# Reordered start-up loads and selection matmuls, earlier and split MLP layers, and a last sample pair finished in two 128-sample halves

A Trainium2 kernel in raw Bass, reviewed for correctness before it was run.

## The reference

~~~python
import numpy as np
import jax
import jax.numpy as jnp
def _softmax(x, axis=-1):
    return jax.nn.softmax(x, axis=axis)
def _gelu(x):
    return jax.nn.gelu(x, approximate=True)
def _silu(x):
    return jax.nn.silu(x)
def _sigmoid(x):
    return jax.nn.sigmoid(x)
def _layernorm(x, axis=-1, eps=1e-05):
    m = jnp.mean(x, axis=axis, keepdims=True)
    v = jnp.var(x, axis=axis, keepdims=True)
    return (x - m) / jnp.sqrt(v + eps)
def _scatter_add(tgt, idx, src, axis=0):
    return tgt.at[idx].add(src)
def _segment_sum(src, seg, n):
    return jax.ops.segment_sum(src, seg, n)
kernel_name = 'mk_dlrm_tower_d1_rec_r8_e66ad3'
def setup_inputs(seed: int=0):
    np.random.seed(seed)
    _w = jnp.asarray
    def _rec_inputs():
        import jax
        import jax.numpy as jnp
        _tk = jax.random.key(seed)
        ids = jnp.stack([jax.random.randint(jax.random.fold_in(_tk, 200 + f), (2048,), 0, v, jnp.int32) for f, v in enumerate([12500, 1250, 1250, 1250, 1000, 1000, 1250, 12500, 12500, 125000, 12500, 1000, 1250, 1000, 12500, 12500, 1000, 1250, 1000, 12500, 1000, 1250, 1000, 1000, 12500, 1250])], axis=1)
        tbl_0 = 0.05 * jax.random.normal(jax.random.fold_in(_tk, 500 + 0), (12500, 128), jnp.float32)
        tbl_1 = 0.05 * jax.random.normal(jax.random.fold_in(_tk, 500 + 1), (1250, 128), jnp.float32)
        tbl_2 = 0.05 * jax.random.normal(jax.random.fold_in(_tk, 500 + 2), (1250, 128), jnp.float32)
        tbl_3 = 0.05 * jax.random.normal(jax.random.fold_in(_tk, 500 + 3), (1250, 128), jnp.float32)
        tbl_4 = 0.05 * jax.random.normal(jax.random.fold_in(_tk, 500 + 4), (1000, 128), jnp.float32)
        tbl_5 = 0.05 * jax.random.normal(jax.random.fold_in(_tk, 500 + 5), (1000, 128), jnp.float32)
        tbl_6 = 0.05 * jax.random.normal(jax.random.fold_in(_tk, 500 + 6), (1250, 128), jnp.float32)
        tbl_7 = 0.05 * jax.random.normal(jax.random.fold_in(_tk, 500 + 7), (12500, 128), jnp.float32)
        tbl_8 = 0.05 * jax.random.normal(jax.random.fold_in(_tk, 500 + 8), (12500, 128), jnp.float32)
        tbl_9 = 0.05 * jax.random.normal(jax.random.fold_in(_tk, 500 + 9), (125000, 128), jnp.float32)
        tbl_10 = 0.05 * jax.random.normal(jax.random.fold_in(_tk, 500 + 10), (12500, 128), jnp.float32)
        tbl_11 = 0.05 * jax.random.normal(jax.random.fold_in(_tk, 500 + 11), (1000, 128), jnp.float32)
        tbl_12 = 0.05 * jax.random.normal(jax.random.fold_in(_tk, 500 + 12), (1250, 128), jnp.float32)
        tbl_13 = 0.05 * jax.random.normal(jax.random.fold_in(_tk, 500 + 13), (1000, 128), jnp.float32)
        tbl_14 = 0.05 * jax.random.normal(jax.random.fold_in(_tk, 500 + 14), (12500, 128), jnp.float32)
        tbl_15 = 0.05 * jax.random.normal(jax.random.fold_in(_tk, 500 + 15), (12500, 128), jnp.float32)
        tbl_16 = 0.05 * jax.random.normal(jax.random.fold_in(_tk, 500 + 16), (1000, 128), jnp.float32)
        tbl_17 = 0.05 * jax.random.normal(jax.random.fold_in(_tk, 500 + 17), (1250, 128), jnp.float32)
        tbl_18 = 0.05 * jax.random.normal(jax.random.fold_in(_tk, 500 + 18), (1000, 128), jnp.float32)
        tbl_19 = 0.05 * jax.random.normal(jax.random.fold_in(_tk, 500 + 19), (12500, 128), jnp.float32)
        tbl_20 = 0.05 * jax.random.normal(jax.random.fold_in(_tk, 500 + 20), (1000, 128), jnp.float32)
        tbl_21 = 0.05 * jax.random.normal(jax.random.fold_in(_tk, 500 + 21), (1250, 128), jnp.float32)
        tbl_22 = 0.05 * jax.random.normal(jax.random.fold_in(_tk, 500 + 22), (1000, 128), jnp.float32)
        tbl_23 = 0.05 * jax.random.normal(jax.random.fold_in(_tk, 500 + 23), (1000, 128), jnp.float32)
        tbl_24 = 0.05 * jax.random.normal(jax.random.fold_in(_tk, 500 + 24), (12500, 128), jnp.float32)
        tbl_25 = 0.05 * jax.random.normal(jax.random.fold_in(_tk, 500 + 25), (1250, 128), jnp.float32)
        _rk = jax.random.fold_in(_tk, 7)
        r_dense_features = -0.000520686 + 1.00062 * jax.random.normal(jax.random.fold_in(_rk, 101), (2048, 128), jnp.float32)
        W_top1 = 0.0405887 * jax.random.normal(jax.random.fold_in(_tk, 801), (607, 512), jnp.float32)
        W_top2 = 0.0441942 * jax.random.normal(jax.random.fold_in(_tk, 802), (512, 256), jnp.float32)
        W_top3 = 0.0625 * jax.random.normal(jax.random.fold_in(_tk, 803), (256, 1), jnp.float32)
        b_top1 = jnp.zeros((512,), jnp.float32)
        b_top2 = jnp.zeros((256,), jnp.float32)
        return (r_dense_features, ids, tbl_0, tbl_1, tbl_2, tbl_3, tbl_4, tbl_5, tbl_6, tbl_7, tbl_8, tbl_9, tbl_10, tbl_11, tbl_12, tbl_13, tbl_14, tbl_15, tbl_16, tbl_17, tbl_18, tbl_19, tbl_20, tbl_21, tbl_22, tbl_23, tbl_24, tbl_25, W_top1, b_top1, W_top2, b_top2, W_top3)
    r_dense_features, ids, tbl_0, tbl_1, tbl_2, tbl_3, tbl_4, tbl_5, tbl_6, tbl_7, tbl_8, tbl_9, tbl_10, tbl_11, tbl_12, tbl_13, tbl_14, tbl_15, tbl_16, tbl_17, tbl_18, tbl_19, tbl_20, tbl_21, tbl_22, tbl_23, tbl_24, tbl_25, W_top1, b_top1, W_top2, b_top2, W_top3 = _rec_inputs()
    def _L0_rec_setup():
        import jax, jax.numpy as jnp
        import numpy as np
        F = 26
        B, D = (2048, 128)
        _IU0, _IU1 = np.triu_indices(F + 1, k=1)
        _IU0 = jnp.asarray(_IU0)
        _IU1 = jnp.asarray(_IU1)
        key = jax.random.key(seed)
        k1, k2 = jax.random.split(key)
        dense_features = jax.random.normal(k1, (B, D), dtype=jnp.float32)
        sparse_features = jax.random.normal(k2, (B, F, D), dtype=jnp.float32)
        return {'dense_features': dense_features, 'sparse_features': sparse_features}
    _L0_rec_all = _L0_rec_setup()
    _L0_rec_in = {k: v for k, v in _L0_rec_all.items() if k in ()}
    del _L0_rec_all
    return {'r_dense_features': r_dense_features, 'ids': ids, 'tbl_0': tbl_0, 'tbl_1': tbl_1, 'tbl_2': tbl_2, 'tbl_3': tbl_3, 'tbl_4': tbl_4, 'tbl_5': tbl_5, 'tbl_6': tbl_6, 'tbl_7': tbl_7, 'tbl_8': tbl_8, 'tbl_9': tbl_9, 'tbl_10': tbl_10, 'tbl_11': tbl_11, 'tbl_12': tbl_12, 'tbl_13': tbl_13, 'tbl_14': tbl_14, 'tbl_15': tbl_15, 'tbl_16': tbl_16, 'tbl_17': tbl_17, 'tbl_18': tbl_18, 'tbl_19': tbl_19, 'tbl_20': tbl_20, 'tbl_21': tbl_21, 'tbl_22': tbl_22, 'tbl_23': tbl_23, 'tbl_24': tbl_24, 'tbl_25': tbl_25, 'W_top1': W_top1, 'b_top1': b_top1, 'W_top2': W_top2, 'b_top2': b_top2, 'W_top3': W_top3}
def reference(r_dense_features, ids, tbl_0, tbl_1, tbl_2, tbl_3, tbl_4, tbl_5, tbl_6, tbl_7, tbl_8, tbl_9, tbl_10, tbl_11, tbl_12, tbl_13, tbl_14, tbl_15, tbl_16, tbl_17, tbl_18, tbl_19, tbl_20, tbl_21, tbl_22, tbl_23, tbl_24, tbl_25, W_top1, b_top1, W_top2, b_top2, W_top3):
    import jax
    import jax.numpy as jnp
    def _L0_rec_ref(dense_features, sparse_features):
        import jax, jax.numpy as jnp
        import numpy as np
        F = 26
        B, D = (2048, 128)
        _IU0, _IU1 = np.triu_indices(F + 1, k=1)
        _IU0 = jnp.asarray(_IU0)
        _IU1 = jnp.asarray(_IU1)
        combined = jnp.concatenate([dense_features[:, None, :], sparse_features], axis=1)
        interactions = jnp.einsum('bfd,bgd->bfg', combined, combined)
        interactions_flat = interactions[:, _IU0, _IU1]
        return jnp.concatenate([dense_features, interactions_flat], axis=1)
    e = jnp.stack([tbl_0[ids[:, 0]], tbl_1[ids[:, 1]], tbl_2[ids[:, 2]], tbl_3[ids[:, 3]], tbl_4[ids[:, 4]], tbl_5[ids[:, 5]], tbl_6[ids[:, 6]], tbl_7[ids[:, 7]], tbl_8[ids[:, 8]], tbl_9[ids[:, 9]], tbl_10[ids[:, 10]], tbl_11[ids[:, 11]], tbl_12[ids[:, 12]], tbl_13[ids[:, 13]], tbl_14[ids[:, 14]], tbl_15[ids[:, 15]], tbl_16[ids[:, 16]], tbl_17[ids[:, 17]], tbl_18[ids[:, 18]], tbl_19[ids[:, 19]], tbl_20[ids[:, 20]], tbl_21[ids[:, 21]], tbl_22[ids[:, 22]], tbl_23[ids[:, 23]], tbl_24[ids[:, 24]], tbl_25[ids[:, 25]]], axis=1)
    z = _L0_rec_ref(r_dense_features, e)
    z = z.reshape(z.shape[0], -1)
    h = jnp.concatenate([z, r_dense_features], axis=1)
    h = jnp.maximum(h @ W_top1 + b_top1, 0.0)
    h = jnp.maximum(h @ W_top2 + b_top2, 0.0)
    y = h @ W_top3
    return y
_drawn_inputs = setup_inputs
def setup_inputs(seed=0):
    import zlib
    import numpy as np
    out = dict(_drawn_inputs(seed))
    spreads = {'b_top1': (0.0, 0.1), 'b_top2': (0.0, 0.1)}
    factors = {}
    for name, (base, spread) in spreads.items():
        noise = np.random.default_rng([zlib.crc32(name.encode()), seed]).standard_normal(out[name].shape)
        drawn = base * np.exp(spread * noise) if base else spread * noise
        out[name] = jnp.asarray(drawn.astype(out[name].dtype))
    for name, factor in factors.items():
        out[name] = (out[name] * factor).astype(out[name].dtype)
    return out
~~~

## The kernel before

This version passed the check below.

~~~python
from contextlib import ExitStack
import concourse.bass as bass
from concourse import mybir
F32 = mybir.dt.float32
I32 = mybir.dt.int32
U32 = mybir.dt.uint32
F32R = mybir.dt.float32r
ALU = mybir.AluOpType
ACT = mybir.ActivationFunctionType
B, D, F = 2048, 128, 26
C = F + 1
T = 128
PAIR = 2 * T
NP = B // PAIR
N1, N2 = 512, 256
QUAD = 4
GS = T // 4
BLK = 4 * C
GB = 4
NG = GS // GB
HALF = C // 2
RPC = 9
KP = RPC * HALF
NCH = C * HALF // KP
M1, M2 = N1 // 128, N2 // 128
SEL_FIRST, SEL = 8, 6
VS = 1000
VC = -(-VS // 128)
VR = VS - 128 * (VC - 1)
STAGES = BLK * GS // (VC * D)
RING = 3
NGATHER = F - SEL
HIGH = -(1 << 12)
def feature_order(sizes):
    last = [n for n in range(F) if sizes[n] == VS][-SEL_FIRST:]
    return [n for n in range(F) if n not in last] + last
def pair_rows():
    rows = [(C + 1) * p + k for p in range(C - 1) for k in range(1, HALF + 1)]
    return rows + [(C + 1) * p + HALF + 1 for p in range(HALF)]
PIECES = ((slice(0, 128), slice(0, VC - 1)), (slice(0, VR), slice(VC - 1, VC)))
def selected(first):
    return SEL_FIRST if first else SEL
def quads(first):
    n = F - selected(first)
    return [range(k, min(k + QUAD, n)) for k in range(0, n, QUAD)]
NQ0, NQ = len(quads(True)), len(quads(False))
def quads_before(i, a):
    if isinstance(i, int) and i == 0:
        return NQ0 * a
    return (2 * i + a) * NQ + 2 * (NQ0 - NQ)
def selected_before(i):
    if isinstance(i, int) and i == 0:
        return 0
    return i * SEL + SEL_FIRST - SEL
def program(nc, x_t, ids, ids_t, tables, w_dense, w_pairs, b1, w2, b2, w3, out):
    ctx = ExitStack()
    with ctx:
        def sb(name, shape, dt=F32):
            return ctx.enter_context(nc.sbuf_tensor(name, shape, dt))
        def ps(name):
            return ctx.enter_context(nc.psum_tensor(name, [128, 512], F32))
        def sem(name):
            return ctx.enter_context(nc.semaphore(name))
        square = nc.dram_tensor("square", (C * C, PAIR), F32, kind="Internal").ap()
        ident = sb("ident", [128, 128])
        index = [sb(f"index{a}", [T, F], I32) for a in range(2)]
        rows = [sb(f"rows{a}", [T, NGATHER, D]) for a in range(2)]
        feats = [sb(f"feats{a}", [D, GS, 4, C]) for a in range(2)]
        prods = [sb(f"prods{a}", [128, BLK, GS]) for a in range(2)]
        piece = [prods[n].rearrange("p c g -> p (c g)")[:, k * VC * D:(k + 1) * VC * D]
                 .rearrange("p (c d) -> p c d", c=VC) for n in range(2) for k in range(STAGES)]
        raw, masked = piece[:STAGES], piece[STAGES:]
        pairs = sb("pairs", [KP, NCH, PAIR])
        ids_all = sb("ids_all", [128, SEL_FIRST, PAIR], I32)
        row_of = sb("row_of", [128, VC], I32)
        onehot = [sb(f"onehot{k}", [128, VC, PAIR], F32R) for k in range(RING)]
        high = [sb(f"high{k}", [128, VC, D], F32R) for k in range(SEL_FIRST)]
        low = [sb(f"low{k}", [128, VC, D], F32R) for k in range(SEL_FIRST)]
        dense = sb("dense", [D, B])
        h1 = sb("h1", [128, M1, PAIR])
        h2 = sb("h2", [128, M2, PAIR])
        wdense = sb("wdense", [D, 2, N1])
        wpairs = sb("wpairs", [KP, NCH, N1])
        w2s = sb("w2s", [128, M1, N2])
        w3s = sb("w3s", [128, M2])
        b1s = sb("b1s", [128, M1])
        b2s = sb("b2s", [128, M2])
        y = sb("y", [1, PAIR])
        p_turn = [ps(f"p_turn{k}") for k in range(2)]
        p_gram = [ps(f"p_gram{k}") for k in range(2)]
        p_sel = [ps(f"p_sel{k}") for k in range(2)]
        p_mlp = [ps(f"p_mlp{k}") for k in range(2)]
        s_zero = sem("s_zero")
        s_ident = sem("s_ident")
        s_row_of = sem("s_row_of")
        s_dense = sem("s_dense")
        s_weights = sem("s_weights")
        s_wdense = sem("s_wdense")
        s_table = [sem(f"s_table{k}") for k in range(SEL_FIRST)]
        s_masked = sem("s_masked")
        s_high = sem("s_high")
        s_low = sem("s_low")
        s_index = [sem(f"s_index{a}") for a in range(2)]
        s_rows = [[sem(f"s_rows{a}_{q}") for q in range(max(NQ, NQ0))] for a in range(2)]
        s_turned = sem("s_turned")
        s_feats = sem("s_feats")
        s_fdense = sem("s_fdense")
        s_ids_all = sem("s_ids_all")
        s_onehot = sem("s_onehot")
        s_sel = sem("s_sel")
        s_fsel = sem("s_fsel")
        s_gram = sem("s_gram")
        s_prods = sem("s_prods")
        s_stored = [sem(f"s_stored{a}") for a in range(2)]
        s_pairs = sem("s_pairs")
        s_h1 = sem("s_h1")
        s_h1r = sem("s_h1r")
        s_h2 = sem("s_h2")
        s_h2r = sem("s_h2r")
        s_y = sem("s_y")
        s_yr = sem("s_yr")
        s_out = sem("s_out")
        s_passed = sem("s_passed")
        block = ctx.enter_context(nc.Block())
        @block.sync
        def _(sp):
            def load_index(i, a):
                sp.dma_start(index[a][:, :], ids[bass.ds((2 * i + a) * T, T), :]).then_inc(s_index[a], 16)
            def load_ids_all(i, first=False):
                n = selected(first)
                src = ids_t[F - n:F, bass.ds(i * PAIR, PAIR)]
                src = src.rearrange("(o f) s -> o f s", o=1).to_broadcast([128, n, PAIR])
                sp.dma_start(ids_all[:, SEL_FIRST - n:SEL_FIRST, :], src).then_inc(s_ids_all, 16)
            for a in range(2):
                load_index(0, a)
            load_ids_all(0, first=True)
            for k in range(SEL_FIRST):
                t = tables[F - SEL_FIRST + k]
                whole = 128 * (VC - 1)
                if k >= STAGES:
                    sp.wait_ge(s_low, 2 * (k - STAGES + 1))
                sp.dma_start(raw[k % STAGES][:, 0:VC - 1, :], t[0:whole, :].rearrange("(c p) d -> p c d", p=128))\
                  .then_inc(s_table[k], 16)
                sp.dma_start(raw[k % STAGES][0:VR, VC - 1, :], t[whole:VS, :]).then_inc(s_table[k], 16)
                if k == 0:
                    sp.dma_start(dense[:, :], x_t).then_inc(s_dense, 16)
                if k == STAGES - 1:
                    sp.dma_start(wdense[:, :, :], w_dense.rearrange("a d n -> d a n")).then_inc(s_weights, 16)
                    sp.dma_start(wpairs[:, :, :], w_pairs.rearrange("c p n -> p c n")).then_inc(s_weights, 16)
                    sp.dma_start(w2s[:, :, :], w2.rearrange("(k p) n -> p k n", p=128)).then_inc(s_weights, 16)
                    sp.dma_start(w3s[:, :], w3).then_inc(s_weights, 16)
                    sp.dma_start(b1s[:, :], b1).then_inc(s_weights, 16)
                    sp.dma_start(b2s[:, :], b2).then_inc(s_weights, 16)
            def store(i, a, first=False):
                sp.wait_ge(s_prods, (2 * i + a + 1) * NG)
                sp.sem_inc(s_passed, 1)
                if a == 0 and not first:
                    sp.wait_ge(s_pairs, 64 * i)
                for j in range(4):
                    dst = square.rearrange("(f g) s -> f g s", g=C)
                    lo = a * T + j * GS
                    own = slice(C * j, C * j + C)
                    sp.dma_start(dst[:, :, lo:lo + GS], prods[a][own, own, :]).then_inc(s_stored[a], 16)
            def read_back(i, first=False):
                for a in range(2):
                    sp.wait_ge(s_stored[a], 64 * i + 64)
                    sp.sem_inc(s_passed, 1)
                if not first:
                    sp.wait_ge(s_h1, M1 * i)
                for c in range(NCH):
                    n = min(RPC, C - 1 - c * RPC)
                    src = bass.AP(square.tensor, ((C + 1) * RPC * c + 1) * PAIR,
                                  [[(C + 1) * PAIR, n], [PAIR, HALF], [1, PAIR]])
                    sp.dma_start(pairs[0:n * HALF, c, :], src).then_inc(s_pairs, 16)
                src = bass.AP(square.tensor, (HALF + 1) * PAIR, [[(C + 1) * PAIR, HALF], [1, PAIR]])
                sp.dma_start(pairs[KP - HALF:KP, NCH - 1, :], src).then_inc(s_pairs, 16)
            def result(i):
                sp.wait_ge(s_yr, i + 1)
                sp.sem_inc(s_passed, 1)
                sp.dma_start(out[:, bass.ds(i * PAIR, PAIR)], y[:, :]).then_inc(s_out, 16)
            def pair(i, first=False, second=False, last=False):
                if not first:
                    store(i - 1, 1, first=second)
                    read_back(i - 1, first=second)
                if not last:
                    sp.wait_ge(s_turned, quads_before(i, 1))
                    sp.sem_inc(s_passed, 1)
                    load_index(i + 1, 0)
                    sp.wait_ge(s_onehot, selected_before(i + 1))
                    sp.sem_inc(s_passed, 1)
                    load_ids_all(i + 1)
                store(i, 0, first=first)
                if not last:
                    sp.wait_ge(s_turned, quads_before(i + 1, 0))
                    sp.sem_inc(s_passed, 1)
                    load_index(i + 1, 1)
                if not first:
                    result(i - 1)
            pair(0, first=True)
            pair(1, second=True)
            with sp.Fori(2, NP - 1) as i:
                pair(i)
            pair(NP - 1, last=True)
            store(NP - 1, 1)
            read_back(NP - 1)
            result(NP - 1)
            sp.wait_ge(s_out, 16 * NP)
        @block.gpsimd
        def _(pool):
            def pair(i, first=False):
                for a in range(2):
                    pool.wait_ge(s_index[a], 16 * (i + 1))
                    pool.sem_inc(s_passed, 1)
                    for q, quad in enumerate(quads(first)):
                        if not first:
                            n = min(q + 1, NQ0) if isinstance(i, int) and i == 1 else q + 1
                            pool.wait_ge(s_turned, quads_before(i - 1, a) + n)
                            pool.sem_inc(s_passed, 1)
                        for f in quad:
                            pool.indirect_dma_start(
                                out=rows[a][:, f, :], out_offset=None, in_=tables[f],
                                in_offset=bass.IndirectOffsetOnAxis(
                                    ap=index[a][:, f:f + 1].bitcast(U32), axis=0),
                            ).then_inc(s_rows[a][q], 16)
            pool.iota(row_of[:, :], pattern=[[128, VC]], base=0, channel_multiplier=1).then_inc(s_row_of, 1)
            pool.wait_ge(s_zero, 1)
            pool.affine_select(out=ident[:, :], in_=ident[:, :], compare_op=ALU.not_equal, fill=1.0,
                               base=0, pattern=[[-1, 128]], channel_multiplier=1).then_inc(s_ident, 1)
            pair(0, first=True)
            pair(1)
            with pool.Fori(2, NP) as i:
                pair(i)
        @block.tensor
        def _(pe):
            def turn(i, a, q, first=False):
                n = quads_before(i, a) + q
                quad = quads(first)[q]
                landed = 16 * len(quad)
                if not first:
                    landed = landed * i + (16 * len(quads(True)[q]) if q < NQ0 else 0)
                pe.wait_ge(s_rows[a][q], landed)
                if not (first and a == 0 and q < 2):
                    pe.wait_ge(s_feats, n - 1)
                nq = NQ0 if first else NQ
                for k, f in enumerate(quad):
                    mm = pe.transpose(p_turn[(nq * a + q) % 2][:, k * T:k * T + T], rows[a][:, f, :],
                                      ident[:, :])
                mm.then_inc(s_turned, 1)
            def select(i, k, first=False):
                m = selected(first)
                n = selected_before(i) + k
                t = SEL_FIRST - m + k
                pe.wait_ge(s_onehot, n + 1)
                if first:
                    pe.wait_ge(s_high, 2 * (t + 1))
                    pe.wait_ge(s_low, 2 * (t + 1))
                if not (first and k < 2):
                    pe.wait_ge(s_fsel, n - 1 if (m % 2 == 0 or k >= 2) else n)
                for c in range(VC):
                    r = 128 if c < VC - 1 else VR
                    hot = onehot[k % RING][0:r, c, :]
                    for part in (high, low):
                        mm = pe.matmul(p_sel[k % 2][:, 0:PAIR], part[t][0:r, c, :], hot,
                                       start=(c == 0 and part is high),
                                       stop=(c == VC - 1 and part is low))
                mm.then_inc(s_sel, 1)
            def gram(i, a, banks):
                t = 2 * i + a
                if banks[0] == 0:
                    pe.wait_ge(s_feats, quads_before(i, a + 1) if a == 0 else quads_before(i + 1, 0))
                    pe.wait_ge(s_fsel, selected_before(i + 1))
                    pe.wait_ge(s_fdense, t + 1)
                for b in banks:
                    n = NG * t + b
                    if not (isinstance(n, int) and n < 2):
                        pe.wait_ge(s_prods, n - 1)
                    for k in range(GB):
                        group = feats[a][:, GB * b + k, :, :].rearrange("d j f -> d (j f)")
                        mm = pe.matmul(p_gram[b % 2][0:BLK, BLK * k:BLK * k + BLK], group, group,
                                       start=True, stop=True)
                    mm.then_inc(s_gram, 1)
            def layer1(i, first=False):
                for m in range(M1):
                    if m >= 2:
                        pe.wait_ge(s_h1r, M1 * i + m - 1)
                    elif m == 0 and not first:
                        pe.wait_ge(s_yr, i)
                    cols = slice(128 * m, 128 * m + 128)
                    o = p_mlp[m % 2][:, 0:PAIR]
                    pe.matmul(o, wdense[:, 0, cols], dense[:, bass.ds(i * PAIR, PAIR)], start=True, stop=False)
                    if m == 0:
                        pe.wait_ge(s_pairs, 64 * (i + 1))
                    for c in range(NCH):
                        mm = pe.matmul(o, wpairs[:, c, cols], pairs[:, c, :], start=False,
                                       stop=(c == NCH - 1))
                    mm.then_inc(s_h1, 1)
            def layers23(i):
                pe.wait_ge(s_h1r, M1 * (i + 1))
                for m in range(M2):
                    for k in range(M1):
                        mm = pe.matmul(p_mlp[m % 2][:, 0:PAIR], w2s[:, k, 128 * m:128 * m + 128], h1[:, k, :],
                                       start=(k == 0), stop=(k == M1 - 1))
                    mm.then_inc(s_h2, 1)
                pe.wait_ge(s_h2r, M2 * (i + 1))
                for k in range(M2):
                    mm = pe.matmul(p_mlp[0][0:1, 0:PAIR], w3s[:, k:k + 1], h2[:, k, :], start=(k == 0),
                                   stop=(k == M2 - 1))
                mm.then_inc(s_y, 1)
            def pair(i, first=False, second=False):
                n = selected(first)
                nq = NQ0 if first else NQ
                for q in range(nq):
                    turn(i, 0, q, first)
                    if q < 2 and not first:
                        gram(i - 1, 1, range(4 * q, 4 * q + 4))
                    if q >= 2:
                        for k in range((q - 2) * n // (nq - 2), (q - 1) * n // (nq - 2)):
                            select(i, k, first)
                for q in range(nq):
                    turn(i, 1, q, first)
                    if q < 2:
                        gram(i, 0, range(4 * q, 4 * q + 4))
                    if q == 2 and not first:
                        layer1(i - 1, first=second)
                    if q == 3 and not first:
                        layers23(i - 1)
            pe.wait_ge(s_ident, 1)
            pair(0, first=True)
            pe.wait_ge(s_weights, 96)
            pe.wait_ge(s_wdense, 1)
            pe.wait_ge(s_dense, 16)
            pair(1, second=True)
            with pe.Fori(2, NP) as i:
                pair(i)
            gram(NP - 1, 1, range(NG))
            layer1(NP - 1)
            layers23(NP - 1)
        @block.scalar
        def _(act):
            def keep(i, a, q, first=False):
                quad = quads(first)[q]
                nq = NQ0 if first else NQ
                act.wait_ge(s_turned, quads_before(i, a) + q + 1)
                dst = feats[a][:, :, :, 1 + quad[0]:1 + quad[-1] + 1].rearrange("d g j f -> d f j g")
                src = p_turn[(nq * a + q) % 2][:, 0:len(quad) * T].rearrange("d (f j g) -> d f j g", j=4, g=GS)
                nc.scalar.activation(dst, src, ACT.Copy).then_inc(s_feats, 1)
            def high_bits(k):
                for n, (p, c) in enumerate(PIECES):
                    act.wait_ge(s_masked, 2 * k + n + 1)
                    nc.scalar.activation(high[k][p, c, :], masked[k % STAGES][p, c, :], ACT.Copy)\
                      .then_inc(s_high, 1)
            def keep_dense(i, a):
                src = dense[:, bass.ds((2 * i + a) * T, T)].rearrange("d (j g) -> d j g", j=4)
                nc.scalar.activation(feats[a][:, :, :, 0].rearrange("d g j -> d j g"), src,
                                     ACT.Copy).then_inc(s_fdense, 1)
            def keep_selected(i, k, first=False):
                m = selected(first)
                f = C - m + k
                if k == 0 and not first:
                    act.wait_ge(s_gram, NG * 2 * i)
                act.wait_ge(s_sel, selected_before(i) + k + 1)
                for a in range(2):
                    src = p_sel[k % 2][:, a * T:a * T + T].rearrange("d (j g) -> d j g", j=4)
                    ins = nc.scalar.activation(feats[a][:, :, :, f].rearrange("d g j -> d j g"), src, ACT.Copy)
                ins.then_inc(s_fsel, 1)
            def keep_prods(i, a, banks, first=False):
                t = 2 * i + a
                if banks[0] == 0 and not first:
                    act.wait_ge(s_stored[a], 64 * i)
                for b in banks:
                    act.wait_ge(s_gram, NG * t + b + 1)
                    src = p_gram[b % 2][0:BLK, 0:GB * BLK].rearrange("p (g c) -> p c g", g=GB)
                    nc.scalar.activation(prods[a][0:BLK, :, GB * b:GB * b + GB], src, ACT.Copy)\
                      .then_inc(s_prods, 1)
            def pair(i, first=False, second=False):
                n = selected(first)
                nq = NQ0 if first else NQ
                if not first:
                    act.wait_ge(s_gram, NG * (2 * i - 1))
                keep_dense(i, 0)
                for q in range(nq):
                    keep(i, 0, q, first)
                    if q < 2 and not first:
                        keep_prods(i - 1, 1, range(4 * q, 4 * q + 4), first=second)
                    if q >= 2:
                        for k in range((q - 2) * n // (nq - 2), (q - 1) * n // (nq - 2)):
                            if first and k + 2 < SEL_FIRST:
                                high_bits(k + 2)
                            keep_selected(i, k, first)
                keep_dense(i, 1)
                for q in range(nq):
                    keep(i, 1, q, first)
                    if q < 2:
                        keep_prods(i, 0, range(4 * q, 4 * q + 4), first=first)
            for k in range(2):
                high_bits(k)
            act.wait_ge(s_dense, 16)
            pair(0, first=True)
            pair(1, second=True)
            with act.Fori(2, NP) as i:
                pair(i)
            keep_prods(NP - 1, 1, range(NG))
        @block.vector
        def _(dve):
            def split(k):
                dve.wait_ge(s_table[k], 32)
                if k >= STAGES:
                    dve.wait_ge(s_high, 2 * (k - STAGES + 1))
                old, bits = raw[k % STAGES], masked[k % STAGES]
                for p, c in PIECES:
                    nc.vector.tensor_scalar(bits[p, c, :].bitcast(I32), old[p, c, :].bitcast(I32),
                                            HIGH, None, ALU.bitwise_and).then_inc(s_masked, 1)
                dve.wait_ge(s_masked, 2 * (k + 1))
                for p, c in PIECES:
                    nc.vector.tensor_tensor(low[k][p, c, :], old[p, c, :], bits[p, c, :],
                                            ALU.subtract).then_inc(s_low, 1)
            def make_onehot(i, k, first=False):
                m = selected(first)
                if k == 0:
                    dve.wait_ge(s_ids_all, 16 * (i + 1))
                if k >= RING:
                    dve.wait_ge(s_sel, selected_before(i) + k - RING + 1)
                elif k == 0 and not first:
                    dve.wait_ge(s_sel, selected_before(i))
                at = ids_all[:, SEL_FIRST - m + k, :]
                at = bass.AP(at.tensor, at.offset, [list(at.ap[0]), [0, VC], [1, PAIR]])
                of = row_of[:, :]
                of = bass.AP(of.tensor, of.offset, [list(of.ap[0]), [1, VC], [0, PAIR]])
                nc.vector.tensor_tensor(onehot[k % RING][:, :, :], at, of, ALU.is_equal).then_inc(s_onehot, 1)
            def mlp(i, second=False):
                for m in range(M1):
                    dve.wait_ge(s_h1, M1 * i + m + 1)
                    nc.vector.tensor_scalar(h1[:, m, :], p_mlp[m % 2][:, 0:PAIR], b1s[:, m:m + 1], 0.0,
                                            ALU.add, ALU.max).then_inc(s_h1r, 1)
                for m in range(M2):
                    dve.wait_ge(s_h2, M2 * i + m + 1)
                    nc.vector.tensor_scalar(h2[:, m, :], p_mlp[m % 2][:, 0:PAIR], b2s[:, m:m + 1], 0.0,
                                            ALU.add, ALU.max).then_inc(s_h2r, 1)
                dve.wait_ge(s_y, i + 1)
                if not second:
                    dve.wait_ge(s_out, 16 * i)
                nc.vector.tensor_copy(y[:, :], p_mlp[0][0:1, 0:PAIR]).then_inc(s_yr, 1)
            nc.vector.memset(ident[:, :], 0.0).then_inc(s_zero, 1)
            dve.wait_ge(s_row_of, 1)
            for k in range(SEL_FIRST):
                split(k)
                make_onehot(0, k, first=True)
            dve.wait_ge(s_weights, 96)
            nc.vector.tensor_tensor(wdense[:, 0, :], wdense[:, 0, :], wdense[:, 1, :], ALU.add)\
                     .then_inc(s_wdense, 1)
            def pair(i, second=False):
                for k in range(SEL):
                    make_onehot(i, k)
                mlp(i - 1, second)
            pair(1, second=True)
            with dve.Fori(2, NP) as i:
                pair(i)
            mlp(NP - 1)
def kernel(**inputs):
    import numpy as np
    import concourse.bacc as bacc
    from concourse.bass_utils import run_bass_kernel_spmd
    w1 = np.asarray(inputs["W_top1"])
    order = feature_order([inputs[f"tbl_{n}"].shape[0] for n in range(F)])
    place = [0] + [1 + n for n in order]
    f, g = np.triu_indices(C, k=1)
    row_of = {(int(p), int(q)): D + n for n, (p, q) in enumerate(zip(f, g))}
    rows = [row_of[tuple(sorted(place[p] for p in divmod(r, C)))] for r in pair_rows()]
    ids = np.asarray(inputs["ids"])[:, order]
    arrays = {
        "in_x_t": np.ascontiguousarray(np.asarray(inputs["r_dense_features"]).T),
        "in_ids": np.ascontiguousarray(ids),
        "in_ids_t": np.ascontiguousarray(ids.T),
        "in_w_dense": np.ascontiguousarray(np.stack([w1[0:D], w1[D + len(f):]])),
        "in_w_pairs": np.ascontiguousarray(w1[rows].reshape(NCH, KP, N1)),
        "in_b1": np.ascontiguousarray(np.asarray(inputs["b_top1"]).reshape(M1, 128).T),
        "in_w2": np.ascontiguousarray(inputs["W_top2"]),
        "in_b2": np.ascontiguousarray(np.asarray(inputs["b_top2"]).reshape(M2, 128).T),
        "in_w3": np.ascontiguousarray(np.asarray(inputs["W_top3"]).reshape(M2, 128).T),
    }
    for n in range(F):
        arrays[f"in_table_{n}"] = np.ascontiguousarray(inputs[f"tbl_{order[n]}"])
    nc = bacc.Bacc("TRN2", target_bir_lowering=False, num_devices=1)
    ap = {k: nc.dram_tensor(k, a.shape, mybir.dt.from_np(a.dtype), kind="ExternalInput").ap()
          for k, a in arrays.items()}
    out = nc.dram_tensor("out_y", (B, 1), F32, kind="ExternalOutput").ap()
    program(nc, ap["in_x_t"], ap["in_ids"], ap["in_ids_t"], [ap[f"in_table_{n}"] for n in range(F)],
            ap["in_w_dense"], ap["in_w_pairs"], ap["in_b1"], ap["in_w2"], ap["in_b2"], ap["in_w3"],
            out.rearrange("s a -> a s"))
    r = run_bass_kernel_spmd(nc, [arrays], core_ids=[0])
    return r.results[0]["out_y"]
~~~

## The change

The change shortens the start and the end of the pipeline. At the start, table loads go ahead of the dense and weight loads, and one-hot selection is spread over every gather quad. In the steady state, layer 1 is interleaved with the Gram matmuls, and layers 2 and 3 are separated by a transpose quad. At the end, the last pair is read back and run through the MLP as two 128-sample tiles, so the first tile's MLP need not wait for the second tile's products to be stored and read back.

~~~diff
--- before.py
+++ after.py
@@ -43,8 +43,15 @@
 def quads(first):
     n = F - selected(first)
     return [range(k, min(k + QUAD, n)) for k in range(0, n, QUAD)]
 NQ0, NQ = len(quads(True)), len(quads(False))
+def selections(q, first):
+    n, start, nq = selected(first), 0 if first else 1, len(quads(first))
+    if first:
+        return range(q * n // nq, (q + 1) * n // nq)
+    if q == 0:
+        return range(0)
+    return range(start + (q - 1) * (n - start) // (nq - 1), start + q * (n - start) // (nq - 1))
 def quads_before(i, a):
     if isinstance(i, int) and i == 0:
         return NQ0 * a
     return (2 * i + a) * NQ + 2 * (NQ0 - NQ)
@@ -141,17 +148,16 @@
                     sp.wait_ge(s_low, 2 * (k - STAGES + 1))
                 sp.dma_start(raw[k % STAGES][:, 0:VC - 1, :], t[0:whole, :].rearrange("(c p) d -> p c d", p=128))\
                   .then_inc(s_table[k], 16)
                 sp.dma_start(raw[k % STAGES][0:VR, VC - 1, :], t[whole:VS, :]).then_inc(s_table[k], 16)
-                if k == 0:
+                if k == STAGES:
                     sp.dma_start(dense[:, :], x_t).then_inc(s_dense, 16)
-                if k == STAGES - 1:
-                    sp.dma_start(wdense[:, :, :], w_dense.rearrange("a d n -> d a n")).then_inc(s_weights, 16)
-                    sp.dma_start(wpairs[:, :, :], w_pairs.rearrange("c p n -> p c n")).then_inc(s_weights, 16)
-                    sp.dma_start(w2s[:, :, :], w2.rearrange("(k p) n -> p k n", p=128)).then_inc(s_weights, 16)
-                    sp.dma_start(w3s[:, :], w3).then_inc(s_weights, 16)
-                    sp.dma_start(b1s[:, :], b1).then_inc(s_weights, 16)
-                    sp.dma_start(b2s[:, :], b2).then_inc(s_weights, 16)
+            sp.dma_start(wdense[:, :, :], w_dense.rearrange("a d n -> d a n")).then_inc(s_weights, 16)
+            sp.dma_start(wpairs[:, :, :], w_pairs.rearrange("c p n -> p c n")).then_inc(s_weights, 16)
+            sp.dma_start(w2s[:, :, :], w2.rearrange("(k p) n -> p k n", p=128)).then_inc(s_weights, 16)
+            sp.dma_start(w3s[:, :], w3).then_inc(s_weights, 16)
+            sp.dma_start(b1s[:, :], b1).then_inc(s_weights, 16)
+            sp.dma_start(b2s[:, :], b2).then_inc(s_weights, 16)
             def store(i, a, first=False):
                 sp.wait_ge(s_prods, (2 * i + a + 1) * NG)
                 sp.sem_inc(s_passed, 1)
                 if a == 0 and not first:
@@ -160,29 +166,30 @@
                     dst = square.rearrange("(f g) s -> f g s", g=C)
                     lo = a * T + j * GS
                     own = slice(C * j, C * j + C)
                     sp.dma_start(dst[:, :, lo:lo + GS], prods[a][own, own, :]).then_inc(s_stored[a], 16)
-            def read_back(i, first=False):
-                for a in range(2):
+            def read_back(i, tiles, first=False):
+                for a in tiles:
                     sp.wait_ge(s_stored[a], 64 * i + 64)
                     sp.sem_inc(s_passed, 1)
                 if not first:
                     sp.wait_ge(s_h1, M1 * i)
+                at, n = tiles[0] * T, len(tiles) * T
                 for c in range(NCH):
-                    n = min(RPC, C - 1 - c * RPC)
-                    src = bass.AP(square.tensor, ((C + 1) * RPC * c + 1) * PAIR,
-                                  [[(C + 1) * PAIR, n], [PAIR, HALF], [1, PAIR]])
-                    sp.dma_start(pairs[0:n * HALF, c, :], src).then_inc(s_pairs, 16)
-                src = bass.AP(square.tensor, (HALF + 1) * PAIR, [[(C + 1) * PAIR, HALF], [1, PAIR]])
-                sp.dma_start(pairs[KP - HALF:KP, NCH - 1, :], src).then_inc(s_pairs, 16)
-            def result(i):
-                sp.wait_ge(s_yr, i + 1)
+                    k = min(RPC, C - 1 - c * RPC)
+                    src = bass.AP(square.tensor, ((C + 1) * RPC * c + 1) * PAIR + at,
+                                  [[(C + 1) * PAIR, k], [PAIR, HALF], [1, n]])
+                    sp.dma_start(pairs[0:k * HALF, c, at:at + n], src).then_inc(s_pairs, 16)
+                src = bass.AP(square.tensor, (HALF + 1) * PAIR + at, [[(C + 1) * PAIR, HALF], [1, n]])
+                sp.dma_start(pairs[KP - HALF:KP, NCH - 1, at:at + n], src).then_inc(s_pairs, 16)
+            def result(u, at, n):
+                sp.wait_ge(s_yr, u + 1)
                 sp.sem_inc(s_passed, 1)
-                sp.dma_start(out[:, bass.ds(i * PAIR, PAIR)], y[:, :]).then_inc(s_out, 16)
+                sp.dma_start(out[:, bass.ds(at, n)], y[:, 0:n]).then_inc(s_out, 16)
             def pair(i, first=False, second=False, last=False):
                 if not first:
                     store(i - 1, 1, first=second)
-                    read_back(i - 1, first=second)
+                    read_back(i - 1, (0, 1), first=second)
                 if not last:
                     sp.wait_ge(s_turned, quads_before(i, 1))
                     sp.sem_inc(s_passed, 1)
                     load_index(i + 1, 0)
@@ -193,19 +200,22 @@
                 if not last:
                     sp.wait_ge(s_turned, quads_before(i + 1, 0))
                     sp.sem_inc(s_passed, 1)
                     load_index(i + 1, 1)
+                if last:
+                    read_back(i, (0,))
                 if not first:
-                    result(i - 1)
+                    result(i - 1, (i - 1) * PAIR, PAIR)
             pair(0, first=True)
             pair(1, second=True)
             with sp.Fori(2, NP - 1) as i:
                 pair(i)
             pair(NP - 1, last=True)
             store(NP - 1, 1)
-            read_back(NP - 1)
-            result(NP - 1)
-            sp.wait_ge(s_out, 16 * NP)
+            read_back(NP - 1, (1,))
+            for a in range(2):
+                result(NP - 1 + a, B - PAIR + a * T, T)
+            sp.wait_ge(s_out, 16 * (NP + 1))
         @block.gpsimd
         def _(pool):
             def pair(i, first=False):
                 for a in range(2):
@@ -278,53 +288,60 @@
                         group = feats[a][:, GB * b + k, :, :].rearrange("d j f -> d (j f)")
                         mm = pe.matmul(p_gram[b % 2][0:BLK, BLK * k:BLK * k + BLK], group, group,
                                        start=True, stop=True)
                     mm.then_inc(s_gram, 1)
-            def layer1(i, first=False):
-                for m in range(M1):
+            def layer1(u, blocks, at, own, first=False):
+                n = own.stop - own.start
+                for m in blocks:
                     if m >= 2:
-                        pe.wait_ge(s_h1r, M1 * i + m - 1)
+                        pe.wait_ge(s_h1r, M1 * u + m - 1)
                     elif m == 0 and not first:
-                        pe.wait_ge(s_yr, i)
+                        pe.wait_ge(s_yr, u)
                     cols = slice(128 * m, 128 * m + 128)
-                    o = p_mlp[m % 2][:, 0:PAIR]
-                    pe.matmul(o, wdense[:, 0, cols], dense[:, bass.ds(i * PAIR, PAIR)], start=True, stop=False)
+                    o = p_mlp[m % 2][:, 0:n]
+                    pe.matmul(o, wdense[:, 0, cols], dense[:, bass.ds(at, n)], start=True, stop=False)
                     if m == 0:
-                        pe.wait_ge(s_pairs, 64 * (i + 1))
+                        pe.wait_ge(s_pairs, 64 * (u + 1))
                     for c in range(NCH):
-                        mm = pe.matmul(o, wpairs[:, c, cols], pairs[:, c, :], start=False,
+                        mm = pe.matmul(o, wpairs[:, c, cols], pairs[:, c, own], start=False,
                                        stop=(c == NCH - 1))
                     mm.then_inc(s_h1, 1)
-            def layers23(i):
-                pe.wait_ge(s_h1r, M1 * (i + 1))
+            def layer2(u, own):
+                pe.wait_ge(s_h1r, M1 * (u + 1))
                 for m in range(M2):
                     for k in range(M1):
-                        mm = pe.matmul(p_mlp[m % 2][:, 0:PAIR], w2s[:, k, 128 * m:128 * m + 128], h1[:, k, :],
+                        mm = pe.matmul(p_mlp[m % 2][:, 0:own.stop - own.start],
+                                       w2s[:, k, 128 * m:128 * m + 128], h1[:, k, own],
                                        start=(k == 0), stop=(k == M1 - 1))
                     mm.then_inc(s_h2, 1)
-                pe.wait_ge(s_h2r, M2 * (i + 1))
+            def layer3(u, own):
+                pe.wait_ge(s_h2r, M2 * (u + 1))
                 for k in range(M2):
-                    mm = pe.matmul(p_mlp[0][0:1, 0:PAIR], w3s[:, k:k + 1], h2[:, k, :], start=(k == 0),
-                                   stop=(k == M2 - 1))
+                    mm = pe.matmul(p_mlp[0][0:1, 0:own.stop - own.start], w3s[:, k:k + 1], h2[:, k, own],
+                                   start=(k == 0), stop=(k == M2 - 1))
                 mm.then_inc(s_y, 1)
+            both = slice(0, PAIR)
             def pair(i, first=False, second=False):
                 n = selected(first)
                 nq = NQ0 if first else NQ
                 for q in range(nq):
                     turn(i, 0, q, first)
+                    if q == 0 and not first:
+                        select(i, 0)
                     if q < 2 and not first:
                         gram(i - 1, 1, range(4 * q, 4 * q + 4))
-                    if q >= 2:
-                        for k in range((q - 2) * n // (nq - 2), (q - 1) * n // (nq - 2)):
-                            select(i, k, first)
+                    for k in selections(q, first):
+                        select(i, k, first)
                 for q in range(nq):
                     turn(i, 1, q, first)
+                    if q < 2 and not first:
+                        layer1(i - 1, (2 * q, 2 * q + 1), (i - 1) * PAIR, both, first=second)
                     if q < 2:
                         gram(i, 0, range(4 * q, 4 * q + 4))
                     if q == 2 and not first:
-                        layer1(i - 1, first=second)
+                        layer2(i - 1, both)
                     if q == 3 and not first:
-                        layers23(i - 1)
+                        layer3(i - 1, both)
             pe.wait_ge(s_ident, 1)
             pair(0, first=True)
             pe.wait_ge(s_weights, 96)
             pe.wait_ge(s_wdense, 1)
@@ -332,10 +349,13 @@
             pair(1, second=True)
             with pe.Fori(2, NP) as i:
                 pair(i)
             gram(NP - 1, 1, range(NG))
-            layer1(NP - 1)
-            layers23(NP - 1)
+            for a in range(2):
+                own = slice(a * T, a * T + T)
+                layer1(NP - 1 + a, range(M1), B - PAIR + a * T, own)
+                layer2(NP - 1 + a, own)
+                layer3(NP - 1 + a, own)
         @block.scalar
         def _(act):
             def keep(i, a, q, first=False):
                 quad = quads(first)[q]
@@ -381,13 +401,14 @@
                 for q in range(nq):
                     keep(i, 0, q, first)
                     if q < 2 and not first:
                         keep_prods(i - 1, 1, range(4 * q, 4 * q + 4), first=second)
-                    if q >= 2:
-                        for k in range((q - 2) * n // (nq - 2), (q - 1) * n // (nq - 2)):
-                            if first and k + 2 < SEL_FIRST:
-                                high_bits(k + 2)
-                            keep_selected(i, k, first)
+                    if q == 1 and not first:
+                        keep_selected(i, 0)
+                    for k in selections(q, first):
+                        if first and k + 2 < SEL_FIRST:
+                            high_bits(k + 2)
+                        keep_selected(i, k, first)
                 keep_dense(i, 1)
                 for q in range(nq):
                     keep(i, 1, q, first)
                     if q < 2:
@@ -426,21 +447,22 @@
                 at = bass.AP(at.tensor, at.offset, [list(at.ap[0]), [0, VC], [1, PAIR]])
                 of = row_of[:, :]
                 of = bass.AP(of.tensor, of.offset, [list(of.ap[0]), [1, VC], [0, PAIR]])
                 nc.vector.tensor_tensor(onehot[k % RING][:, :, :], at, of, ALU.is_equal).then_inc(s_onehot, 1)
-            def mlp(i, second=False):
+            def mlp(u, own, first=False):
+                n = own.stop - own.start
                 for m in range(M1):
-                    dve.wait_ge(s_h1, M1 * i + m + 1)
-                    nc.vector.tensor_scalar(h1[:, m, :], p_mlp[m % 2][:, 0:PAIR], b1s[:, m:m + 1], 0.0,
+                    dve.wait_ge(s_h1, M1 * u + m + 1)
+                    nc.vector.tensor_scalar(h1[:, m, own], p_mlp[m % 2][:, 0:n], b1s[:, m:m + 1], 0.0,
                                             ALU.add, ALU.max).then_inc(s_h1r, 1)
                 for m in range(M2):
-                    dve.wait_ge(s_h2, M2 * i + m + 1)
-                    nc.vector.tensor_scalar(h2[:, m, :], p_mlp[m % 2][:, 0:PAIR], b2s[:, m:m + 1], 0.0,
+                    dve.wait_ge(s_h2, M2 * u + m + 1)
+                    nc.vector.tensor_scalar(h2[:, m, own], p_mlp[m % 2][:, 0:n], b2s[:, m:m + 1], 0.0,
                                             ALU.add, ALU.max).then_inc(s_h2r, 1)
-                dve.wait_ge(s_y, i + 1)
-                if not second:
-                    dve.wait_ge(s_out, 16 * i)
-                nc.vector.tensor_copy(y[:, :], p_mlp[0][0:1, 0:PAIR]).then_inc(s_yr, 1)
+                dve.wait_ge(s_y, u + 1)
+                if not first:
+                    dve.wait_ge(s_out, 16 * u)
+                nc.vector.tensor_copy(y[:, 0:n], p_mlp[0][0:1, 0:n]).then_inc(s_yr, 1)
             nc.vector.memset(ident[:, :], 0.0).then_inc(s_zero, 1)
             dve.wait_ge(s_row_of, 1)
             for k in range(SEL_FIRST):
                 split(k)
@@ -450,13 +472,14 @@
                      .then_inc(s_wdense, 1)
             def pair(i, second=False):
                 for k in range(SEL):
                     make_onehot(i, k)
-                mlp(i - 1, second)
+                mlp(i - 1, slice(0, PAIR), first=second)
             pair(1, second=True)
             with dve.Fori(2, NP) as i:
                 pair(i)
-            mlp(NP - 1)
+            for a in range(2):
+                mlp(NP - 1 + a, slice(a * T, a * T + T))
 def kernel(**inputs):
     import numpy as np
     import concourse.bacc as bacc
     from concourse.bass_utils import run_bass_kernel_spmd
~~~

## The check

The check is the build for the chip, then a run in the instruction-level simulator with its race detector on. The run must end, and the outputs must be finite and agree with the reference within bounds. The ways it can end:

A. it passes
B. a data race: two accesses to the same memory (SBUF, PSUM or DRAM) that nothing orders, a PSUM bank conflict among them
C. a semaphore race: a wait that different increments can meet, or an increment or clear that is not ordered with a wait and can change what the wait sees
D. deadlock or hang: instructions wait on each other for ever, whether the build finds the cycle, the simulator stops, or the run times out
E. NaN or inf turns up in an output or on the way
F. wrong values: finite, but they differ from the reference by more than the check allows
G. a read of memory that was never written or still holds another tile's data, or an access out of bounds
H. the build refuses the kernel: no space, an operand or instruction that the hardware rules do not allow, or a check of the builder such as low-precision accumulation
I. the chip stops the program with an error

## The review, before the run

**Selection split.** NQ0 = NQ = 5. For the first pair `selections` gives 0 | 1,2 | 3 | 4,5 | 6,7. Later pairs get none | 1 | 2 | 3 | 4,5, plus the explicit `select(i, 0)`. PE and ACT each visit every k once, in the same order. Safe.

**Start-up cycle.**
- `split(5)` needs `s_high` 6, from `high_bits(2)`, which ACT runs in q = 0 after only the first transpose.
- `make_onehot(0, 3)` needs `s_sel` 1. `select(0, 0)` needs only the first table's pieces and one-hot.
- `high_bits(7)` needs `split(7)`, which follows `make_onehot(0, 6)` and needs `s_sel` 4. PE supplies that in q = 2.
- The dense load at `k == STAGES` waits only for `s_low` 2, and ACT asks for it after `high_bits(1)`. The weights come after `s_low` 10, which is reachable.
- No cycle found.

**Early `select(i, 0)`.** `p_sel[0]` was last used at global index n-2, and the wait `s_fsel >= n-1` covers that with 8 or 6 selections. `keep_selected(i, 0)` writes both `feats` buffers, but only after `s_gram >= NG*2*i`. Safe.

**Layer 1 in two parts.**
- Blocks 0 and 1 wait for `s_yr` and `s_pairs`. Blocks 2 and 3 wait for `s_h1r` at 4u+1 and 4u+2.
- Each PSUM group closes before the Gram matmuls start, and `p_mlp` is a separate bank pair.
- The SP `read_back(i-1)` depends only on first-half PE work, so the earlier `s_pairs` wait does not block it.

**Tail counts.**
- MLP passes are u = 0..8.
- `s_yr` reaches 9 and `s_out` reaches 144 = 16*(NP+1).
- `s_h1r` reaches 36 and `s_h2r` reaches 18.
- `y` is reused after `s_out >= 16*u`.
- Output offsets 1792 and 1920 are right.

**Tail buffers.** The two half read-backs write disjoint columns of `pairs`. Both follow `s_h1 >= 28`, so layer 1 of pair 6 has finished reading. In `square`, `store(7, 1)` writes columns 128–255 while columns 0–127 may still be being read. These are disjoint.

**`s_pairs` in the tail: least trusted.**
- Every read-back is four DMAs, or 64 counts. In the old code read-back i waited for `s_h1 >= M1*i`. Layer 1 of i-1 had therefore already passed its own `s_pairs` wait, and only one batch could be outstanding.
- Now `read_back(i, (0,))` raises 448 to 512 and `read_back(NP - 1, (1,))` raises 512 to 576. Both use the same `i` = 7, so both wait for the same `s_h1 >= 28`.
- Between them SP waits for `s_yr >= 7`, `s_prods >= 128` and `s_stored[1] >= 512`. None of these follows from completion of the first half's read-back, and `store` waits for `s_pairs` only when `a == 0`.
- PE executes `pe.wait_ge(s_pairs, 64 * (u + 1))` with u = 7, which is 512. Up to eight DMAs, 128 counts, can then be outstanding above 448. Three DMAs of the first half and one of the second also make 512.
- The wait then does not prove that columns 0–127 have landed. The Trainium skill's "DMA: Bandwidth & Descriptors" page states that DMAs from one issuing engine do not complete in FIFO order, and that two in flight on one semaphore can satisfy a wait early.
- In likely timing the first half lands microseconds before the second is issued, so values would probably be right. The order rests on time alone.
- Elsewhere the program gives concurrent streams their own semaphores (`s_table[k]`, `s_rows[a][q]`, `s_stored[a]`) or waits for the full total (`s_weights` 96). A second `s_pairs`, or an SP wait for 512 before the second half, would close the hole.

**Numerics and shapes.** Sums keep their order and dtypes, and N = 128 matmuls fit a bank. No new unwritten reads: rows 104–116 of the last chunk are still filled by the extra DMA.

Chances: A 24, B 7, C 61, D 3, E 1, F 1, G 1, H 2, I 0.

Forecast: C.

## The result

The version failed with a semaphore race.

~~~text
SemaphoreRace: SP (I-271) increments semaphore 140:s_pairs from 512 to 528 and is not ordered after PE (I-1721)'s wait for it >= 512, which can be met by SP (I-255) (incremented it to 464), SP (I-256) (incremented it to 480), SP (I-257) (incremented it to 496), SP (I-258) (incremented it to 512) and also by SP (I-256) (incremented it to 480), SP (I-257) (incremented it to 496), SP (I-258) (incremented it to 512) and this update: on hardware the wait may pass after either.
~~~

## The repair

A later version passed the same check. Against the failing version:

~~~diff
--- before.py
+++ after.py
@@ -120,6 +120,7 @@
         s_prods = sem("s_prods")
         s_stored = [sem(f"s_stored{a}") for a in range(2)]
         s_pairs = sem("s_pairs")
+        s_last = sem("s_last")
         s_h1 = sem("s_h1")
         s_h1r = sem("s_h1r")
         s_h2 = sem("s_h2")
@@ -174,13 +175,14 @@
                 if not first:
                     sp.wait_ge(s_h1, M1 * i)
                 at, n = tiles[0] * T, len(tiles) * T
+                done = s_last if tiles == (1,) else s_pairs
                 for c in range(NCH):
                     k = min(RPC, C - 1 - c * RPC)
                     src = bass.AP(square.tensor, ((C + 1) * RPC * c + 1) * PAIR + at,
                                   [[(C + 1) * PAIR, k], [PAIR, HALF], [1, n]])
-                    sp.dma_start(pairs[0:k * HALF, c, at:at + n], src).then_inc(s_pairs, 16)
+                    sp.dma_start(pairs[0:k * HALF, c, at:at + n], src).then_inc(done, 16)
                 src = bass.AP(square.tensor, (HALF + 1) * PAIR + at, [[(C + 1) * PAIR, HALF], [1, n]])
-                sp.dma_start(pairs[KP - HALF:KP, NCH - 1, at:at + n], src).then_inc(s_pairs, 16)
+                sp.dma_start(pairs[KP - HALF:KP, NCH - 1, at:at + n], src).then_inc(done, 16)
             def result(u, at, n):
                 sp.wait_ge(s_yr, u + 1)
                 sp.sem_inc(s_passed, 1)
@@ -289,7 +291,7 @@
                         mm = pe.matmul(p_gram[b % 2][0:BLK, BLK * k:BLK * k + BLK], group, group,
                                        start=True, stop=True)
                     mm.then_inc(s_gram, 1)
-            def layer1(u, blocks, at, own, first=False):
+            def layer1(u, blocks, at, own, first=False, last=False):
                 n = own.stop - own.start
                 for m in blocks:
                     if m >= 2:
@@ -300,7 +302,10 @@
                     o = p_mlp[m % 2][:, 0:n]
                     pe.matmul(o, wdense[:, 0, cols], dense[:, bass.ds(at, n)], start=True, stop=False)
                     if m == 0:
-                        pe.wait_ge(s_pairs, 64 * (u + 1))
+                        if last:
+                            pe.wait_ge(s_last, 64)
+                        else:
+                            pe.wait_ge(s_pairs, 64 * (u + 1))
                     for c in range(NCH):
                         mm = pe.matmul(o, wpairs[:, c, cols], pairs[:, c, own], start=False,
                                        stop=(c == NCH - 1))
@@ -352,7 +357,7 @@
             gram(NP - 1, 1, range(NG))
             for a in range(2):
                 own = slice(a * T, a * T + T)
-                layer1(NP - 1 + a, range(M1), B - PAIR + a * T, own)
+                layer1(NP - 1 + a, range(M1), B - PAIR + a * T, own, last=(a == 1))
                 layer2(NP - 1 + a, own)
                 layer3(NP - 1 + a, own)
         @block.scalar
~~~

## Which parts matter

Each of these was run through the same check:

- only the part of the repair at lines 123 to 123 (from `s_h1 = sem("s_h1")`) of the failing version: failed with a semaphore race, as before
- only the part of the repair at lines 292 to 292 (from `def layer1(u, blocks, at, own, first=False):`) of the failing version: failed with a semaphore race, as before
- the repair without its part at lines 181 to 183 (from `sp.dma_start(pairs[0:k * HALF, c, at:at + n], src).then_inc(s_pairs, 1`) of the failing version: failed with a semaphore race, as before
- the repair without its part at lines 303 to 303 (from `pe.wait_ge(s_pairs, 64 * (u + 1))`) of the failing version: deadlocked ("DeadlockException: Deadlock detected! / simulate(): machine quiescent with 46 timeline(s) still parked — deadlock: /   core 0 I-1753: parked on DeviceAcquire { device: Engine { engine: PE, component: WAIT_STAGE }, role: OTHER, parts: DeviceParts { mask: 65535, mode: 0 } }")
- the repair without its part at lines 355 to 355 (from `layer1(NP - 1 + a, range(M1), B - PAIR + a * T, own)`) of the failing version: deadlocked ("DeadlockException: Deadlock detected! / simulate(): machine quiescent with 46 timeline(s) still parked — deadlock: /   core 0 I-1753: parked on DeviceAcquire { device: Engine { engine: PE, component: WAIT_STAGE }, role: OTHER, parts: DeviceParts { mask: 65535, mode: 0 } }")

## Why

**The fault.** Two batches of DMAs raise `s_pairs` in the tail, and nothing keeps the second behind the PE wait for the first.

`read_back(i, (0,))` in the last `pair`, and `read_back(NP - 1, (1,))` after it, each issue four DMAs with `.then_inc(s_pairs, 16)`. The read-backs of pairs 0 to 6 have brought the count to 7 × 64 = 448. The first half takes it to 512 and the second to 576.

PE waits with `pe.wait_ge(s_pairs, 64 * (u + 1))`. At u = 7 the value is 512.

**Counting it out on SP.** After the first half (I-255 to I-258) come three instructions of `result`, six of `store(NP - 1, 1)` and three before the DMAs of the second `read_back`. That is twelve, so I-271 is the first DMA of the second half. The message names these five: 464, 480, 496 and 512 from the first half, then 512 to 528 from I-271. Three of the first half plus I-271 also make 64.

**Why nothing orders them.**
- Before I-271, SP waits for `s_yr` 7, `s_prods` 128, `s_stored[1]` 512 and `s_h1` 28.
- On PE, the work behind `s_yr` 7, `s_prods` 128 and `s_h1` 28 comes before `layer1` at u = 7. The `s_stored[1]` wait follows SP's own stores.
- So SP can reach I-271 before PE passes I-1721.
- `store` waits for `s_pairs` only when `a == 0`, so `store(NP - 1, 1)` adds nothing.

The version before the change was safe. Each read-back i after the first waited for `s_h1` at `M1 * i`, so layer 1 of pair i - 1 had already passed its own `s_pairs` wait. Splitting the last pair made two read-backs share i = 7, and so share one `s_h1` bound of 28.

**The repair.** Two changes remove the fault together. `done = s_last if tiles == (1,) else s_pairs`, used by both `dma_start` lines, sends the second half's increments to `s_last`. `pe.wait_ge(s_last, 64)` under `if last:` makes PE wait for them there. `s_pairs` now stops at 512, so only the four first-half DMAs can meet that wait. `s_last` has four increments and one wait for their full sum. This cures the fault, because neither half's wait can now be met with an increment from the other half.

**What the partial runs decide.**
- Declaring `s_last` alone, or the new `layer1` signature alone, leaves the race. They are plumbing.
- Without the changed `then_inc` lines the race returns, so moving the increments is what removes the ambiguity.
- Without the new wait, or without `last=(a == 1)`, PE still waits for `s_pairs` 576 at u = 8, while SP never raises it beyond 512. Counting PE instructions from I-1721 (three, four, five and five for `layer1`, nine for `layer2`, three for `layer3`, then a wait and a matmul) puts that second wait at I-1753, the one parked instruction that the quoted message shows. It is a count that never arrives, not a circle of waits.

The selection spread, the reordered loads, the interleaved `layer1` blocks and the split of layers 2 and 3 are untouched by the repair, so they have nothing to do with it.

**Not settled.** An SP wait for `s_pairs` 512 before the second half would also keep the first half's data in order, but whether the checker accepts it was not run. Whether values ever came out wrong is not shown.

## On a chip

It could do harm: if a first-half DMA is still in flight when increments of the second half arrive, layer 1 at u = 7 can read columns 0–127 of `pairs` while they still hold the previous pair, and outputs for samples 1792 to 1919 would be wrong with no error. The Trainium skill's "DMA: Bandwidth & Descriptors" page says that DMAs from one issuing engine need not complete in order, and reports stale reads on trn2 when two in flight shared a semaphore. The window is probably narrow here, since the second half is issued only after another store has landed; that is inference from the code and was not run.

## The review in hindsight

The review was right in both letter and cause. The step that decided it was comparing what bounded the outstanding read-backs before and after: "Both use the same `i` = 7, so both wait for the same `s_h1 >= 28`." It then checked each SP wait between the two halves, noticed that `store` waits for `s_pairs` only when `a == 0`, and arrived at the message's own sum: "Three DMAs of the first half and one of the second also make 512."

It also proposed a second semaphore, which is what the repair used. Its other proposal, an SP wait for 512, was stated to "close the hole"; that holds for the data, but no run shows that the checker accepts it. The start-up and selection passages cleared lines that the repair later left unchanged, and that version passed.

## What to carry to other kernels

When one unit of work is split into two that keep the same semaphore, find what used to limit the stream to one batch in flight, and check that its bound still advances between the halves. A wait written with a loop index stops separating batches when two of them use the same index. For DMA batches, list every subset of increments, parts of a DMA's 16 included, that can sum to the awaited value; if there is more than one, and a later batch that can be issued before the wait passes belongs to one, give it its own semaphore or hold its issue until the wait has passed. Move the increments and the waits together: here either one alone left the race or deadlocked.
